# A change to a kernel

A Trainium2 kernel in raw Bass. Each change is traced through the code before it is run; then its result is given, and at the end why.

## The inputs

The reference program's inputs, by name, type and shape:

~~~text
x: float32 [2048, 128]
adj: float32 [2048, 2048]
L0_gnn_W: float32 [128, 128]
L0_gnn_bias: float32 [128]
L0_gnn_b: float32 [1]
L0_ffn_gate_w: float32 [128, 16]
L0_ffn_gate_b: float32 [16]
L0_ffn_w1: float32 [16, 128, 256]
L0_ffn_w2: float32 [16, 128, 256]
L0_ffn_w3: float32 [16, 256, 128]
L1_gnn_W1: float32 [64, 128]
L1_gnn_W2: float32 [64, 64]
L1_gnn_W3: float32 [64, 128]
L1_gnn_U1: float32 [2, 128, 128]
L1_gnn_U2: float32 [2, 128, 128]
L1_gnn_ln_g: float32 [128]
L1_gnn_ln_b: float32 [128]
L1_ffn_Wr: float32 [128, 8]
L1_ffn_br: float32 [8]
L1_ffn_W1: float32 [8, 128, 256]
L1_ffn_b1: float32 [8, 256]
L1_ffn_W2: float32 [8, 256, 128]
L1_ffn_b2: float32 [8, 128]
L1_ffn_gamma: float32 [128]
L1_ffn_beta: float32 [128]
~~~

## The kernel

This version passes the check below. Parts that the changes do not touch are left out, as marked.

~~~python
import math
from contextlib import ExitStack
import concourse.bass as bass
from concourse import mybir
ALU = mybir.AluOpType
ACT = mybir.ActivationFunctionType
F32 = mybir.dt.float32
BF16 = mybir.dt.bfloat16
I32 = mybir.dt.int32
U32 = mybir.dt.uint32
AX_X = mybir.AxisListType.X
P = 128
N = 2048
D = 128
NT = N // P
CH = 512
NC = N // CH
TPC = CH // P
LN_EPS = 1e-5
class Chain:
# ... lines 21 to 34 left out
    def leave(self, times):
        assert self.n == self.per, f"the loop's body marks {self.n}"
        self.base, self.n = 0, self.outer + times * self.per
def bcast(ap, shape):
    return ap.to_broadcast(shape)
def build(nc, x, adj, L0_gnn_W, L0_gnn_bias, L0_gnn_b, L0_ffn_gate_w, L0_ffn_gate_b, L0_ffn_w1,
# ... lines 41 to 43 left out
    with ExitStack() as ctx:
# ... lines 45 to 48 left out
        adjT = sb("adjT", [P, NT, N], BF16)
# ... lines 50 to 60 left out
        identb = sb("identb", [P, P], BF16)
# ... lines 62 to 67 left out
        bank = ctx.enter_context(nc.psum_tensor("bank", [P, 8, CH], F32))
# ... lines 69 to 81 left out
        def inv_root(ch, y_, v_, t_):
            ch.link(nc.vector.tensor_scalar(y_.bitcast(I32), v_.bitcast(I32), -0.5, MAGIC, ALU.mult, ALU.add))
            for _ in range(3):
# ... lines 85 to 105 left out
        PR = 2 * CH
# ... lines 107 to 110 left out
        slots_lo, e1, e2, pm, acc, yT, wraw, wT = carve(
            4 * CH * TPC // 2, 2 * PR, EB * PR, 4 * PR, PR, CH, D, D)
        slot = [v.bitcast(BF16).rearrange("p (s n) -> p s n", s=TPC) for v in
                [slots_lo[:, k * 2 * CH:(k + 1) * 2 * CH] for k in range(4)] +
                [w[:, k * 2 * CH:(k + 1) * 2 * CH] for w in (kk, qq) for k in range(2)]]
# ... lines 116 to 138 left out
        E, H = L0_ffn_w1.shape[0], L0_ffn_w1.shape[2]
        HC = H // P
        SB = 2 * P
        MB = (2 * N + E * (SB - 1)) // SB
# ... lines 143 to 150 left out
        xs, yb = (v.rearrange("p (k a d) -> p k a d", k=NB, a=2) for v in (xs, yb))
        xsT = xsT.rearrange("p (k n) -> p k n", k=2)
        sil, gb = (v.rearrange("p (k c n) -> p k c n", k=2, c=HC) for v in (sil, gb))
        small = sb("small", [P, P])
        parts = sb("parts", [P, 3, NT, D], BF16)
        room, at = parts[:, :, :, :].rearrange("p k t d -> p (k t d)").bitcast(F32), [0]
        def part(n):
            at[0] += n
            assert at[0] <= 3 * NT * D // 2
            return room[:, at[0] - n:at[0]]
        xgT, gatew, gateb, upper = part(CH), part(E), part(E), part(P)
        gl = part(NT * E).rearrange("p (t e) -> p t e", t=NT)
        m8 = part(NT * 8).rearrange("p (t e) -> p t e", t=NT)
        i8 = part(NT * 8).bitcast(U32).rearrange("p (t e) -> p t e", t=NT)
        idx = part(2 * NT).rearrange("p (k t) -> p k t", k=2)
        csum_done, tail_set, payload, dest_ready = (sem("b_" + v) for v in ("csum_done", "tail_set", "payload",
                                                                           "dest_ready"))
        oh = part(2 * TPC * E).rearrange("p (k t e) -> p k t e", k=2, t=TPC)
        ohs = part(NT * E).rearrange("p (t e) -> p t e", t=NT)
        cum = part((NT + 1) * E).rearrange("p (t e) -> p t e", t=NT + 1)
        slotno = part(TPC * E).rearrange("p (t e) -> p t e", t=TPC)
        posf = part(2 * NT).rearrange("p (k t) -> p k t", k=2)
        gsm = part(4 * NT).rearrange("p (k t) -> p k t", k=4)
        iotai, iotaf, first_row = part(MB).bitcast(I32), part(MB), part(E)
        tab = part(8 * E).rearrange("p (k e) -> p k e", k=8)
        rows_m = part(6 * MB).rearrange("p (k m) -> p k m", k=6)
        pos = part(2 * NT).bitcast(U32).rearrange("p (k t) -> p k t", k=2)
        block_e, block_at = part(MB).bitcast(I32), part(MB).bitcast(I32)
        tail_at = part(E).bitcast(I32)
        cmp_ = acc[:, 0:MB * E]
        cnt3 = yT[:, 0:E * MAXB].rearrange("p (e j) -> p e j", e=E)
        (TOK, E0, W0, DW) = range(D, W)
        xg = xa2[:, :, :].rearrange("p t d -> p (t d)")[:, 0:2 * TPC * W].rearrange("p (t d) -> p t d", t=2 * TPC)
        REG = N + SB
        xs_dram = nc.dram_tensor("xs_scratch", (E * REG + SB, W), F32).ap()
        ys_dram = nc.dram_tensor("ys_scratch", (2 * N + MB * SB, D), F32).ap()
        tail = hacc[:, :, :].rearrange("p t d -> p (t d)")[:, 0:2 * W]
        tail3 = tail.rearrange("p (a d) -> p a d", a=2)
        csum, glb = part(E), part(TPC * E).rearrange("p (t e) -> p t e", t=TPC)
        toki, tokf = part(NT).bitcast(I32), part(NT)
        trashi = part(2).bitcast(I32)
        dest = part(2 * MB).bitcast(U32).rearrange("p (m a) -> p m a", m=MB)
        k1, t1, dest0 = (part(4).rearrange("p (k a) -> p k a", k=2) for _ in range(3))
        w_ready = sem("b_w_ready")
        scattered = [sem(f"b_scattered{k}") for k in range(2)]
        wy = part(2 * NB).rearrange("p (k a) -> p k a", k=NB)
        def zero_rows(eng, at_):
            return eng.dma_start(xs_dram[at_, :].rearrange("(p a) d -> p (a d)", p=P), tail)
        def zero_tail(eng, e):
            at_ = eng.value_load(tail_at[0:1, e:e + 1], min_val=0, max_val=E * REG - SB)
            zero_rows(eng, bass.ds(at_, SB)).then_inc(zeroed, 16)
        (ld_g, ln_ready, xg_ready, xT_done, xT_out, gl_done, l21, e21, oh_ready, rank_done, pos_ready,
         block_ready, at_ready, tail_ready, rsum_done, rsum_out, rsum_in) = (sem("b_" + v) for v in (
             "ld_g", "ln_ready", "xg_ready", "xT_done", "xT_out", "gl_done", "l21", "e21", "oh_ready",
             "rank_done", "pos_ready", "block_ready", "at_ready", "tail_ready", "rsum_done", "rsum_out",
             "rsum_in"))
        b_ld, b_xld, b_st = ([sem(f"{v}{k}") for k in range(NB)] for v in ("b_ld", "b_xld", "b_st"))
        b_got = [sem(f"b_got{c}") for c in range(NC)]
        zeroed = sem("zeroed")
        (t_done, t_out, h_done, sil_done, g_ready, d_done, y_out, b_x) = (sem("b_" + v) for v in (
            "t_done", "t_out", "h_done", "sil_done", "g_ready", "d_done", "y_out", "x_done"))
        DA = L1_gnn_W1.shape[0]
        STEPS = L1_gnn_U1.shape[0]
        raws = big[:, 8192:8192 + 3 * P + 2 * STEPS * D]
        raw, raw1, raw2 = (raws[:, k * P:(k + 1) * P] for k in range(3))
        rawU = raws[:, 3 * P:].rearrange("p (k d) -> p k d", k=2 * STEPS)
        wkk = small
        wqq = sb("wqq", [P, 2 * DA])
        UT = sb("UT", [P, 2 * STEPS, D])
        lng = sb("lng", [P, D])
        negb = sb("negb", [P, P], BF16)
        c_ld, c_ldg, c_wt, c_wt_out, c_id = (sem("c_" + v) for v in ("ld", "ldg", "wt", "wt_out", "id"))
        def load_y(eng, k):
            for j in range(NB):
                eng.wait_ge(b_st[j], 32 * ((MB - 1 - j) // NB + 1))
            rows = ys_dram[k * N:(k + 1) * N, :].rearrange("(p t) d -> p t d", t=NT)
            for c in range(NC):
                ts = slice(c * TPC, (c + 1) * TPC)
                eng.dma_start(yg[:, k, ts, :], rows[:, ts, :]).then_inc(b_got[c], 16)
        def pair_of(jp, c):
# ... lines 231 to 236 stand in the diff
                for c in range(NC):
                    sp.dma_start(res[:, c * TPC:(c + 1) * TPC, :],
                                 x.rearrange("(t p) d -> p t d", p=P)[:, c * TPC:(c + 1) * TPC, :]).then_inc(ld_x[c], 16)
                sp.dma_start(wraw, L0_gnn_W).then_inc(ld_w, 16)
                sp.dma_start(biasb, bcast(L0_gnn_bias.rearrange("(a n) -> a n", a=1), [P, D])).then_inc(ld_bias, 16)
                sp.dma_start(gatew, L0_ffn_gate_w).then_inc(ld_g, 16)
                sp.dma_start(gateb, bcast(L0_ffn_gate_b.rearrange("(a n) -> a n", a=1), [P, E])).then_inc(ld_g, 16)
                def load(m):
                    k = m % NB
                    e = bass.ds(sp.value_load(block_e[0:1, m:m + 1], min_val=0, max_val=E - 1), 1)
                    if m >= NB:
                        sp.wait_ge(d_done, m - NB + 1)
                    sp.dma_start(wb1[:, k, :], L0_ffn_w1[e].rearrange("a p h -> (a p) h")).then_inc(b_ld[k], 16)
                    sp.dma_start(wb2[:, k, :], L0_ffn_w2[e].rearrange("a p h -> (a p) h")).then_inc(b_ld[k], 16)
                    sp.dma_start(wb3[:, k, :, :], L0_ffn_w3[e].rearrange("a (c p) d -> (a p) c d", p=P)
                                 ).then_inc(b_ld[k], 16)
                sp.wait_ge(tail_set, 1)
                sp.wait_ge(adj_ld[NS - 1], 16 * (NC * NC // NS))
                zero_rows(sp, slice(E * REG, E * REG + SB)).then_inc(zeroed, 16)
                sp.wait_ge(tail_ready, 1)
                for e in range(0, E, 2):
                    zero_tail(sp, e)
                sp.wait_ge(block_ready, 1)
                for m in range(MB):
                    load(m)
                def row(v):
                    return bcast(v.rearrange("(a n) -> a n", a=1), [P, D])
                sp.dma_start(raw[0:DA, :], L1_gnn_W3).then_inc(c_ld, 16)
                sp.dma_start(raw1[0:DA, :], L1_gnn_W1).then_inc(c_ld, 16)
                sp.dma_start(raw2[0:DA, 0:DA], L1_gnn_W2).then_inc(c_ld, 16)
                for n in range(STEPS):
                    sp.dma_start(rawU[:, n, :], L1_gnn_U1[n]).then_inc(c_ld, 16)
                    sp.dma_start(rawU[:, STEPS + n, :], L1_gnn_U2[n]).then_inc(c_ld, 16)
                sp.wait_ge(bias_in, NC)
                sp.dma_start(lnb[:, :], row(L1_gnn_ln_b)).then_inc(c_ldg, 16)
                sp.dma_start(lng[:, :], row(L1_gnn_ln_g)).then_inc(c_ldg, 16)
                load_y(sp, 0)
            @block.gpsimd
            def _(pool):
                def load(u):
                    c, q = divmod(u, NC)
                    if u >= NS:
                        pool.wait_ge(tr_done, 2 * (u - NS) + 2)
                    pool.dma_start(slot[u % NS], adj[c * CH:(c + 1) * CH, q * CH:(q + 1) * CH].rearrange(
                        "(s p) n -> p s n", p=P)).then_inc(adj_ld[u % NS], 16)
                load(0)
                ch = Chain(pool, ach_p)
                ch.mark(nc.gpsimd.memset(ident[:, :], 0.0))
                ch.link(nc.gpsimd.memset(identb[:, :], 0.0))
                for m in (ident, identb):
                    nc.gpsimd.affine_select(out=m[:, :], in_=m[:, :], compare_op=ALU.not_equal, fill=1.0, base=0,
                                            pattern=[[-1, P]], channel_multiplier=1).then_inc(consts, 1)
                nc.gpsimd.memset(ones[:, :], 1.0).then_inc(consts, 1)
                nc.gpsimd.memset(onesb[:, :], 1.0).then_inc(consts, 1)
                pool.wait_ge(ld_x[NC - 1], 16)
                for u in range(1, NS):
                    load(u)
                nc.gpsimd.iota(iotai, pattern=[[1, MB]], base=0, channel_multiplier=0).then_inc(consts, 1)
                nc.gpsimd.iota(toki, pattern=[[1, NT]], base=0, channel_multiplier=NT).then_inc(consts, 1)
                nc.gpsimd.iota(trashi, pattern=[[1, 2]], base=N, channel_multiplier=2).then_inc(consts, 1)
                nc.gpsimd.memset(tail, 0.0).then_inc(consts, 1)
                pool.wait_ge(consts, 4)
                nc.gpsimd.affine_select(out=upper, in_=ones[:, :], compare_op=ALU.is_gt, fill=0.0, base=0,
                                        pattern=[[1, P]], channel_multiplier=-1).then_inc(consts, 1)
                nc.gpsimd.memset(cum[:, 0, :], 0.0).then_inc(consts, 1)
                pool.wait_ge(ld_bias, 16)
                pool.wait_ge(wn_ready, NT)
                pool.wait_ge(xn_ready, NT)
                for c in range(NC):
                    ts = slice(c * TPC, (c + 1) * TPC)
                    nc.gpsimd.tensor_tensor(res[:, ts, :], res[:, ts, :], bcast(biasb.unsqueeze(1), [P, TPC, D]),
                                            ALU.add).then_inc(bias_in, 1)
                for u in range(NS, NC * NC):
                    load(u)
                for c in range(NC):
                    pool.wait_ge(pos_ready, c + 1)
                    pool.wait_ge(payload, c + 1)
                    pool.wait_ge(xg_ready, (c + 1) * TPC)
                    for t in range(c * TPC, (c + 1) * TPC):
                        for k in range(2):
# ... lines 317 to 320 left out
                nc.gpsimd.affine_select(out=negb[:, :], in_=negb[:, :], compare_op=ALU.not_equal, fill=-1.0, base=0,
                                        pattern=[[-1, P]], channel_multiplier=1).then_inc(c_id, 1)
                pool.wait_ge(rsum_done, NC)
                for t in range(NT):
                    d = adjT[:, t, t * P:(t + 1) * P]
                    nc.gpsimd.tensor_tensor(d, d, identb[:, :], ALU.add).then_inc(c_id, 1)
                for m in range(MB):
                    pool.wait_ge(y_out, 2 * m + 2)
# ... lines 329 to 333 left out
            def _(dve):
# ... lines 335 to 443 left out
                def take_wnT(c):
                    dve.wait_ge(wnT_done, c + 1)
                    nc.vector.tensor_copy(xnT[:, c * CH:(c + 1) * CH], bank[:, 5, :]).then_inc(wnT_out, 1)
# ... lines 447 to 499 left out
                cm = cmp_.rearrange("p (m e) -> p m e", m=MB)
                bm = [P, MB, E]
# ... lines 502 to 541 left out
                for m in range(MB):
# ... lines 543 to 548 left out
                    if m + 1 < MB:
# ... lines 550 to 554 left out
            def _(act):
# ... lines 556 to 583 left out
                nc.scalar.activation(xnT[:, 0:CH], bank[:, 5, :], ACT.Copy).then_inc(wnT_out, 1)
# ... lines 585 to 620 left out
                for c in range(NC):
                    act.wait_ge(rsum_done, c + 1)
                    nc.scalar.activation(kk[0:1, c * CH:(c + 1) * CH], bank[0:1, c, :], ACT.Copy
# ... lines 624 to 636 left out
                def take_y(m):
# ... lines 638 to 641 left out
                    for a in range(2):
                        nc.scalar.activation(yb[:, m % NB, a, :], bank[:, 6 + m % 2, a * P:(a + 1) * P], ACT.Copy,
                                             scale=wy[:, m % NB, a:a + 1]).then_inc(y_out, 1)
# ... lines 645 to 651 left out
                for m in range(MB):
                    if m + 1 < MB:
                        take_xT(m + 1)
                    if m and m + NB - 1 < MB:
# ... lines 656 to 663 left out
                take_y(MB - 1)
# ... lines 665 to 680 left out
            def _(pe):
# ... lines 682 to 689 left out
                def turn_adj(q):
# ... lines 691 to 694 left out
                    for k in range(2):
                        for s in range(TPC):
                            j = (2 * (q % 2) + k) * P
                            mm = nc.tensor.transpose(bankb[:, 6, (k * TPC + s) * P:(k * TPC + s + 1) * P],
                                                     slot[u % NS][:, s, j:j + P], identb[:, :])
                    mm.then_inc(tr_done, 1)
                def score(q):
# ... lines 702 to 706 left out
                    for k in range(2):
                        jt = 2 * p + k
                        mm = nc.tensor.matmul(bank[:, 2 * (q % 2) + k, :], xnT[:, jt * P:(jt + 1) * P],
                                              xnT[:, c * CH:(c + 1) * CH], start=True, stop=True)
                    mm.then_inc(s_done, 1)
                def gather(q):
# ... lines 713 to 720 left out
                    for k in range(2):
                        jt = 2 * p + k
                        mm = nc.tensor.matmul(bank[:, 4 + c % 2, :], xn[:, jt, :], pm[:, q % 4, k * CH:(k + 1) * CH],
                                              start=(jt == 0), stop=(jt == NT - 1))
                    mm.then_inc(pm_used, 1)
                def finish(c):
# ... lines 727 to 729 left out
                    for t in range(TPC):
                        for k in range(2):
                            mm = nc.tensor.matmul(bank[:, 7, t:t + 1], acc[:, k * CH + t * P:k * CH + (t + 1) * P],
# ... lines 733 to 779 left out
                    if q == 1:
                        turn_wn(3)
                    if q == 5:
                        pe.wait_ge(ld_g, 32)
                        pe.wait_ge(consts, 4)
                        nc.tensor.matmul(bank[:, 7, 0:E], ones[:, :], gatew, start=True, stop=True).then_inc(csum_done, 1)
                    if q == 3:
                        pe.wait_ge(ld_w, 16)
                        pe.wait_ge(wnT_out, NC)
                        nc.tensor.transpose(bank[:, 5, 0:D], wraw, ident[:, :]).then_inc(wT_done, 1)
                        pe.wait_ge(consts, 4)
                    if q + 2 < NQ:
                        turn_adj(q + 2)
                    gather(q)
                    if q + AHEAD < NQ:
                        score(q + AHEAD)
                    if c and p == 0:
                        finish(c - 1)
                    if c and p == 2:
                        turn_x(c - 1)
                    if c and p == 3:
                        gate_logits(c - 1)
                    if c and p == 5:
                        rank(c - 1)
                def add_rows(c):
                    for jt in range(NT):
                        mm = nc.tensor.matmul(bank[0:1, c, :], onesb[:, 0:1], adjT[:, jt, c * CH:(c + 1) * CH],
                                              start=(jt == 0), stop=(jt == NT - 1))
                    mm.then_inc(rsum_done, 1)
                finish(NC - 1)
                turn_x(NC - 1)
                gate_logits(NC - 1)
                add_rows(0)
                rank(NC - 1)
                for c in range(1, NC):
                    add_rows(c)
                def turn(m):
                    pe.wait_ge(b_xld[m % NB], 16 * (m // NB + 1))
                    if m >= 2:
                        pe.wait_ge(t_out, m - 1)
                    for a in range(2):
                        mm = nc.tensor.transpose(bank[:, m % 2, a * P:(a + 1) * P], xs[:, m % NB, a, 0:D], ident[:, :])
                    mm.then_inc(t_done, 1)
                def down(m):
                    pe.wait_ge(g_ready, m + 1)
                    if m >= 2:
                        pe.wait_ge(y_out, 2 * m - 2)
                    for a in range(2):
                        for c in range(HC):
                            mm = nc.tensor.matmul(bank[:, 6 + m % 2, a * P:(a + 1) * P],
                                                  gb[:, m % 2, c, a * P:(a + 1) * P], wb3[:, m % NB, c, :],
                                                  start=(c == 0), stop=(c == HC - 1))
                    mm.then_inc(d_done, 1)
                pe.wait_ge(rsum_out, NC)
                turn(0)
                for m in range(MB):
                    if m + 1 < MB:
                        turn(m + 1)
                    pe.wait_ge(t_out, m + 1)
                    pe.wait_ge(b_ld[m % NB], 48 * (m // NB + 1))
                    if m >= 2:
                        pe.wait_ge(g_ready, m - 1)
                    for w, b in ((wb1, 2), (wb2, 4)):
                        for c in range(HC):
                            mm = nc.tensor.matmul(bank[:, b + m % 2, c * SB:(c + 1) * SB], w[:, m % NB, c * P:(c + 1) * P],
                                                  xsT[:, m % 2, :], start=True, stop=True)
                    mm.then_inc(h_done, 1)
                    if m:
                        down(m - 1)
                down(MB - 1)
                pe.wait_ge(c_ld, 16 * (3 + 2 * STEPS))
                nc.tensor.transpose(bank[:, 4, 0:DA], raw[0:DA, :], ident[0:DA, 0:DA]).then_inc(c_wt, 1)
                nc.tensor.transpose(bank[0:DA, 5, 0:DA], raw2[0:DA, 0:DA], ident[0:DA, 0:DA]).then_inc(c_wt, 1)
                for k in range(2 * STEPS):
                    mm = nc.tensor.transpose(bank[:, 3, k * D:(k + 1) * D], rawU[:, k, :], ident[:, :])
                mm.then_inc(c_wt, 1)
                pe.wait_ge(c_wt_out, 2)
                nc.tensor.matmul(bank[:, 2, 0:DA], raw1[0:DA, :], raw2[0:DA, DA:2 * DA], start=True, stop=True
                                 ).then_inc(c_wt, 1)
                for t in range(NT):
# ... lines 860 to 865 stand in the diff
        GW = G * P
        NSEG = (8, 16)
        ROUNDS = (4, 5)
        EXACT = 40
        SLACK = 1e-6
        OCTAVE = 2.0 ** 23
        ONE = 127.0 * OCTAVE
        FIRST = -6.0
        SLOPE = 0.7
        REACH = 40.0
        assert STEPS == 2
        (prob, mk, MT) = carve(2 * G * N, G * N, NT * GW)
        prob = prob.rearrange("p (b s n) -> p b s n", b=2, s=G)
        mk = mk.rearrange("p (s n) -> p s n", s=G)
        ranks = MT[:, 0:N]
        MT = MT.rearrange("p (j i) -> p j i", j=NT)
        low = hacc[:, :, :].rearrange("p t d -> p (t d)")
        h = xn
        w_ = xnT[:, :].rearrange("p (t d) -> p t d", t=NT)
        I8 = mybir.dt.int8
        waste0 = mk[:, 0, :].bitcast(I8).rearrange("p (s k n) -> p s k n", s=G, k=2)
        waste1 = UT[:, :, :].rearrange("p k d -> p (k d)").bitcast(I8)
        def tries(g, s, k):
            return 4 + 8 * (g - 1) + 2 * (2 * k + s) if g else 2 * s + k
        tv = sb("tv", [P, G, 8 * max(ROUNDS)])
        cand = sb("cand", [P, 2, G, 64])
        cand1 = cand[:, :, :, :].rearrange("p b s n -> p (b s n)").rearrange("p (s n) -> p s n", s=G)
        top = sb("top", [P, G, 8 * max(ROUNDS)])
        cum = sb("cum", [P, G, 8 * max(ROUNDS)])
        rm8 = sb("rm8", [P, 8])
        rm16 = sb("rm16", [P, 16])
        negm = sb("negm", [P, 2, G])
        Z = sb("Z", [P, 2, G])
        st = sb("st", [P, 16, G])
        (T_, TB, F_, GE, Q_, FH, V_, SM, LO, HI, THETA, EX, EM, MH, DH) = range(15)
        bt = sb("bt", [P, 13, G])
        (B_R1, B_S1, B_R2, B_S2, B_T2, B_TB, B_TB1, B_TG, B_Y, B_B, B_C, B_U, B_V) = range(13)
        first = sb("first", [P, 1])
        fl = sb("fl", [P, 2 * G])
        eq8 = sb("eq8", [P, 2, G, 8])
        iota8 = sb("iota8", [P, 8])
        cand2 = sb("cand2", [P, G, 128])
        fsc = sb("fsc", [P, 2, G])
        rinv = sb("rinv", [P, NT])
        any4i = sb("any4i", [P, 2 * NG], I32)
        def S(k):
            return st[:, k, :]
        def S1(k, s):
            return st[:, k, s:s + 1]
        def names(prefix, *n):
            return [sem(prefix + "_" + x) for x in n]
        (c_xn, c_xn_a, c_xT, c_xT_v, c_xT_a, c_kk, c_kk_v, c_kk_a, c_qq, c_qq_v, c_qq_a, c_resb, cch_v) = names(
            "c", "xn", "xn_a", "xT", "xT_v", "xT_a", "kk", "kk_v", "kk_a", "qq", "qq_v", "qq_a", "resb", "ch_v")
        (l_done, nm_ready, p_ready, m_ready, f_ready, flags_up, flags_sum, tq_done, mt_out, pv_done, rx_done, rx_added,
         xa_out, ab_done, ab_part, ab_fin, w_done, sp_done, sp_part, tried, counted, c_ready, found, u_done, u_act,
         u_dve, add_done) = names(
            "c", "l_done", "nm_ready", "p_ready", "m_ready", "f_ready", "flags_up", "flags_sum", "tq_done", "mt_out",
            "pv_done", "rx_done", "rx_added", "xa_out", "ab_done", "ab_part", "ab_fin", "w_done", "sp_done", "sp_part",
            "tried", "counted", "c_ready", "found", "u_done", "u_act", "u_dve", "add_done")
        KB = ((4, 5, 6, 7), (0, 1, 2, 3))
        QB = ((0, 4, 5, 6), (0, 4, 5, 6))
        LAST = (3, 7)
        UB = (7, 5, 6)
        WB = (4, 6)
        WU = [7, 4, 7, 4, 7, 4, 4, 4]
        RXG = (4, 4, 5, 5, 6, 6, 7, 7)
        PV_FIRST = [k + 1 < RXG[k] + k % 2 for k in range(NG)]
        def ab_of(q):
            b = 4 + 2 * (q % 2)
            return bank[:, b:b + 2, :].rearrange("p b (t k d) -> p (b t) k d", t=2, k=STEPS)
        def rows4(v):
            return v.rearrange("p (t d) -> p t d", t=TPC)
        ED, HD = L1_ffn_W1.shape[0], L1_ffn_W1.shape[2]
        HCD = HD // P
        CAPACITY = float(math.ceil(N * 1.25 / ED))
        w1all = kk[:, 0:ED * HD].rearrange("p (e h) -> p e h", e=ED)
        w2all = qq[:, 0:ED * HCD * D].rearrange("p (e k) -> p e k", e=ED)
        b2all = hacc[:, 0:ED, :]
        gam, bet, dbr = hacc[:, ED, :], hacc[:, ED + 1, :], hacc[:, ED + 2, :]
        b1all = hacc[:, ED + 3, 0:ED * HCD].rearrange("p (e c) -> p e c", e=ED)
# ... lines 946 to 963 left out
        FIRST_TILES = (NG - 1) * G
        EARLY = 2 * TPC
        XS = [(0, 4), (4, 8), (8, 12), (12, FIRST_TILES), (FIRST_TILES, NT)]
# ... lines 967 to 969 left out
        def chunk_of(ap, c):
            return ap[:, c * CH:(c + 1) * CH]
        def tile_of(ap, t):
            return ap[:, t * P:(t + 1) * P]
        with nc.Block() as block:
            @block.sync
            def _(sp):
# ... lines 977 to 997 left out
            def _(pool):
# ... lines 999 to 1004 left out
                for q in range(NC):
                    ts = slice(q * TPC, (q + 1) * TPC)
                    hB = xa2[:, ts, :]
                    pool.wait_ge(ab_part, 3 * q + 3)
# ... lines 1009 to 1066 left out
                def norm_of(ts):
# ... lines 1068 to 1082 left out
                    for _ in range(3):
# ... lines 1084 to 1130 left out
            def _(dve):
# ... lines 1132 to 1245 left out
                def take_w(u):
                    dve.wait_ge(rx_done, u + 1)
                    dve.wait_ge(ab_part, 3 * NC)
# ... lines 1249 to 1444 left out
                nc.vector.tensor_copy(xnT[:, N - CH:N - GW], bank[:, LAST[0], 0:GW]).then_inc(c_xT_v, 1)
                dve.wait_ge(c_kk, n * NC + NC)
                nc.vector.tensor_copy(kk[:, N - CH:N - GW], bank[:, LAST[0], 0:GW]).then_inc(c_kk_v, 1)
# ... lines 1448 to 1512 left out
                dve.wait_ge(d_xT, len(XS) + 1)
# ... lines 1514 to 1578 left out
            def _(act):
# ... lines 1580 to 1634 left out
                def take_ab(q):
                    act.wait_ge(ab_done, q + 1)
                    nc.scalar.activation(hacc[:, q * TPC:(q + 1) * TPC, :], ab_of(q)[:, :, 0, :], ACT.Copy
                                         ).then_inc(ab_part, 1)
                    nc.scalar.activation(parts[:, 0, q * TPC:(q + 1) * TPC, :], ab_of(q)[:, :, 1, :], ACT.Copy
                                         ).then_inc(ab_part, 1)
                    nc.scalar.activation(xa2[:, q * TPC:(q + 1) * TPC, :], ab_of(q)[:, :, 1, :], ACT.Copy
                                         ).then_inc(ab_part, 1)
# ... lines 1643 to 1693 left out
                def take_h(i):
                    a, e = XS[i]
# ... lines 1696 to 1711 left out
                nc.scalar.activation(xnT[:, 3 * CH:], hacc[:, 3 * TPC:, :].rearrange("p t d -> p (t d)"), ACT.Copy
# ... lines 1713 to 1733 left out
                for i in range(2, len(XS)):
# ... lines 1735 to 1762 left out
            def _(pe):
# ... lines 1764 to 1782 left out
                def logits(n, g, s, ready=None, chunks=range(NC)):
# ... lines 1784 to 1786 left out
                    for c in chunks:
# ... lines 1788 to 1790 left out
                        nc.tensor.matmul(bank[:, c, :], qq[lo:lo + DA, (g * G + s) * P:(g * G + s + 1) * P],
                                         kk[lo:lo + DA, c * CH:(c + 1) * CH], start=True, stop=True
                                         ).then_inc(l_done, 1)
                def rx_tile(b, i, t):
                    for jt in range(NT):
                        for k in range(3):
                            mm = nc.tensor.matmul(bank[:, b, i * P:(i + 1) * P], adjT[:, jt, t * P:(t + 1) * P],
# ... lines 1798 to 1800 left out
                def rx_first(u):
                    if u == 0:
                        pe.wait_ge(c_id, NT + 1)
                        pe.wait_ge(ab_fin, NC)
                        pe.wait_ge(c_kk_a, 2 + 4)
                    elif u == 1:
                        pe.wait_ge(c_qq_v, 2 + 1)
                    elif u == 2:
                        pe.wait_ge(u_dve, NC)
                    else:
                        pe.wait_ge(w_done, G * (u - 1 if u < 6 else u) + 1)
                    for s in range(G):
                        mm = rx_tile(WU[u], s, G * u + s)
                    mm.then_inc(rx_done, 1)
                def rx(g):
                    if g:
                        pe.wait_ge(rx_added, G * g)
                    else:
                        pe.wait_ge(sp_part, 12)
                    for s in range(G):
                        mm = rx_tile(4, s, g * G + s)
                    mm.then_inc(rx_done, 1)
                def make_ab(q):
                    if q >= 2:
                        pe.wait_ge(ab_part, 3 * (q - 1))
                    if q == 2:
                        pe.wait_ge(c_qq_v, 2)
                        pe.wait_ge(c_qq_a, 2)
                    b = 4 + 2 * (q % 2)
                    for i in range(TPC):
                        o = (i % 2) * STEPS * D
                        mm = nc.tensor.matmul(bank[:, b + i // 2, o:o + STEPS * D], tile_of(xnT, q * TPC + i),
                                              UT[:, 0:STEPS, :].rearrange("p k d -> p (k d)"), start=True, stop=True)
                    mm.then_inc(ab_done, 1)
                def less_w(half, j):
                    if j == 0:
                        pe.wait_ge(w_done, NT + 1)
                        pe.wait_ge(mt_out, (NG + 2 + half) * 4 * G)
                    for i in range(2):
                        q = 2 * half + i
                        if j:
                            pe.wait_ge(sp_part, 6 * half + 2 * (j - 1) + i + 1)
                        mm = nc.tensor.matmul(bank[:, WB[i], :], ident[:, :],
                                              xnT[:, q * CH:(q + 1) * CH], start=True, stop=(j == 0))
                        for k in range(j):
                            mm = nc.tensor.matmul(bank[:, WB[i], :], negb[:, :],
                                                  parts[:, k, q * TPC:(q + 1) * TPC, :].rearrange("p t d -> p (t d)"),
                                                  start=False, stop=(k == j - 1))
                        mm.then_inc(sp_done, 1)
                def turn_mk(n, g, ks):
                    gg = n * NG + g
                    for k in ks:
                        s, q = divmod(k, 4)
                        if k == 0:
                            pe.wait_ge(m_ready, gg + 1)
                        if gg or k >= 2:
                            pe.wait_ge(mt_out, gg * 4 * G + k - 1)
                        for j in range(4):
                            jt = 4 * q + j
                            mm = nc.tensor.transpose(bank[:, 5 + q % 2, j * P:(j + 1) * P],
                                                     mk[:, s, jt * P:(jt + 1) * P], ident[:, :])
                        mm.then_inc(tq_done, 1)
                def pv(n, g, s):
                    gg = n * NG + g
                    pe.wait_ge(mt_out, gg * 4 * G + 4 * (s + 1))
                    if s == 0:
                        if n == 0 and g:
                            pe.wait_ge(xa_out, G * g)
                        if n and g == 0:
                            pe.wait_ge(w_done, G * 5 + 1)
                        if n and g:
                            pe.wait_ge(add_done, G * g)
                    src = xa2 if n else h
                    for jt in range(NT):
                        mm = nc.tensor.matmul(bank[:, 7, s * P:(s + 1) * P], MT[:, jt, s * P:(s + 1) * P],
                                              src[:, jt, :], start=(jt == 0), stop=(jt == NT - 1))
                    mm.then_inc(pv_done, 1)
                def flag_sum(gg):
                    pe.wait_ge(flags_up, 2 * (gg + 1))
                    pe.wait_ge(mt_out, gg * 4 * G)
                    if gg == NG:
# ... lines 1882 to 1887 stand in the diff
                    pe.wait_ge(c_xT_a if c % 2 else c_xT_v, c // 2 + 1)
                    make_kk(0, c)
                    if c == 0:
                        make_qq(0, c)
                def ready0(c):
                    if c == 0:
                        pe.wait_ge(c_qq_v, 1)
                    pe.wait_ge(c_kk_v if c % 2 else c_kk_a, c // 2 + 1)
                logits(0, 0, 0, ready0)
                make_ab(0)
                make_ab(1)
                logits(0, 0, 1)
                pe.wait_ge(ab_part, 6)
                for c in range(1, NC):
                    make_qq(0, c)
# ... lines 1903 to 1910 stand in the diff
                        logits(0, g + 1, 0)
                    else:
                        pe.wait_ge(p_ready, NG * G)
                        make_kk(1, 0)
                    turn_mk(0, g - 1, range(2, 4))
                    if g == NG - 1:
                        make_kk(1, 1)
                    turn_mk(0, g - 1, range(4, 8))
                    if g % 2 and g > 1:
                        turn_x(1, g // 2 - 1)
                    pv(0, g - 1, 0)
                    if g + 1 < NG:
                        logits(0, g + 1, 1)
                    else:
                        pe.wait_ge(c_xT_a, 2 + 3)
                        make_kk(1, 2)
                        pe.wait_ge(c_kk_a, 2 + 1)
                        make_qq(1, 0)
                    flag_sum(g)
                    pv(0, g - 1, 1)
                turn_mk(0, NG - 1, range(8))
                for s in range(G):
                    pv(0, NG - 1, s)
                def ready1(c):
                    if c == 0:
                        pe.wait_ge(c_qq_a, 2 + 1)
                    pe.wait_ge(c_kk_a, 2 + c + 1)
                    if c == 3:
                        pe.wait_ge(c_kk_v, 2 + 1)
                logits(1, 0, 0, ready1, range(NC - 1))
                pe.wait_ge(xa_out, NT)
                for i, b in enumerate(LAST):
                    for k in range(2):
                        t = NT - 4 + 2 * i + k
                        mm = nc.tensor.transpose(bank[:, b, k * P:(k + 1) * P], xa2[:, t, :], ident[:, :])
                    mm.then_inc(c_xT, 1)
                make_qq(1, 1)
                for i, b in enumerate(LAST):
                    pe.wait_ge(c_xT_a if i else c_xT_v, 2 + (4 if i else 1))
                    o = N - CH + i * GW
                    nc.tensor.matmul(bank[:, b, 0:GW], wkk[:, :], xnT[:, o:o + GW], start=True, stop=True
                                     ).then_inc(c_kk, 1)
                def u_quad(p):
                    for k in range(2):
                        j = 2 * p + k
                        if j < 3:
                            pe.wait_ge(c_qq_v, 2 + 1 + j)
                        elif k:
                            pe.wait_ge(u_dve, (j - 3) // 2 + 1)
                        else:
                            pe.wait_ge(u_act, (j - 3) // 2 + 1)
                        if j == 0:
                            pe.wait_ge(w_done, G)
                        for i in range(TPC):
                            mm = nc.tensor.matmul(bank[:, UB[j % 3], i * P:(i + 1) * P], tile_of(xnT, p * TPC + i),
                                                  UT[:, STEPS + k, :], start=True, stop=True)
                        mm.then_inc(u_done, 1)
                def turn_h(i):
                    a, e = XS[i]
                    if i == len(XS) - 1:
                        pe.wait_ge(add_done, NT)
                    for t in range(a, e):
                        if t < EARLY:
                            pe.wait_ge(d_xn_p, t + 1)
                        else:
                            pe.wait_ge(d_xn, t + 1 - EARLY)
                        mm = nc.tensor.transpose(bank[:, XB[i], (t - a) * P:(t - a + 1) * P], h[:, t, :], ident[:, :])
                    mm.then_inc(d_xT, 1)
                logits(1, 0, 0, ready1, range(NC - 1, NC))
                for c in range(2, NC):
                    make_qq(1, c)
                rx_first(0)
                logits(1, 0, 1)
                for p in range(2):
                    u_quad(p)
                logits(1, 1, 0)
                for p in range(2, NC):
                    u_quad(p)
                logits(1, 1, 1)
                rx_first(1)
                rx_first(2)
                rx_first(3)
                rx_first(4)
                logits(1, 2, 0)
                rx_first(5)
                flag_sum(NG)
                for g in range(1, NG + 1):
                    if g in (3, 4):
                        pe.wait_ge(sp_part, 6 * (g - 2))
                    turn_mk(1, g - 1, range(2))
                    if g + 1 < NG:
                        logits(1, g + 1, 1)
                    turn_mk(1, g - 1, range(2, 8))
                    if g == 1:
                        rx_first(6)
                    for k in range(0, NG, 2):
                        if RXG[k] == g:
                            rx(k)
                    pv(1, g - 1, 0)
                    if g + 2 < NG:
                        logits(1, g + 2, 0)
                    pv(1, g - 1, 1)
                    if g == 1:
                        rx_first(7)
                    if g in (2, 3):
                        for j in range(3):
                            less_w(g - 2, j)
                    for k in range(1, NG, 2):
                        if RXG[k] == g:
                            rx(k)
                    if g == NG - 1:
# ... lines 2022 to 2031 stand in the diff
                nc.tensor.matmul(bank[:, 0, 8:8 + ED], meanb, wr, start=True, stop=True).then_inc(d_xT, 1)
                def up(c):
                    for u in range(2 * HCD):
                        v = c * 2 * HCD + u
                        if v >= 4:
# ... lines 2037 to 2042 stand in the diff
                for c in range(NC):
                    if c + 1 < NC:
                        up(c + 1)
                    pe.wait_ge(d_hid, (c + 1) * 2 * HCD)
                    for t in range(TPC):
                        for u in range(2 * HCD):
                            mm = nc.tensor.matmul(bank[:, 4 + c, t * P:(t + 1) * P], hid[:, c % 2, u, t * P:(t + 1) * P],
                                                  dw2s[:, u // HCD, u % HCD, :], start=(u == 0), stop=(u == 2 * HCD - 1))
                    mm.then_inc(d_y, 1)
_INS = ("x", "adj", "L0_gnn_W", "L0_gnn_bias", "L0_gnn_b", "L0_ffn_gate_w", "L0_ffn_gate_b", "L0_ffn_w1", "L0_ffn_w2",
        "L0_ffn_w3", "L1_gnn_W1", "L1_gnn_W2", "L1_gnn_W3", "L1_gnn_U1", "L1_gnn_U2", "L1_gnn_ln_g", "L1_gnn_ln_b",
        "L1_ffn_Wr", "L1_ffn_br", "L1_ffn_W1", "L1_ffn_b1", "L1_ffn_W2", "L1_ffn_b2", "L1_ffn_gamma", "L1_ffn_beta")
def kernel(**inputs):
    import concourse.bacc as bacc
    import numpy as np
    from concourse.bass_utils import run_bass_kernel_spmd
    nc = bacc.Bacc("TRN2", target_bir_lowering=False, num_devices=1)
    arrays, args = {}, []
    for name in _INS:
        a = np.ascontiguousarray(inputs[name])
        arrays[f"in_{name}_dram"] = a
        args.append(nc.dram_tensor(f"in_{name}_dram", a.shape, mybir.dt.from_np(a.dtype), kind="ExternalInput").ap())
    out = nc.dram_tensor("out_dram", (N, D), F32, kind="ExternalOutput").ap()
    build(nc, *args, out)
    r = run_bass_kernel_spmd(nc, [arrays], core_ids=[0])
    return r.results[0]["out_dram"]
~~~

## The check

Each version is built for the chip and then run in the instruction-level simulator with its race detector on. The run must end, and the outputs must be finite and agree with the reference within bounds. A version can fail by a data race, a semaphore race, a deadlock, NaN or inf, wrong values, a read of memory that it has not written, or a refusal by the build. The simulator fills memory that was never written with NaN and refuses most reads of bytes that still belong to an earlier tile.

## Change 1, to the kernel above

~~~diff
--- before.py
+++ after.py
@@ -231,6 +231,9 @@
             return adjT[:, 2 * jp:2 * jp + 2, c * CH:(c + 1) * CH]
         def two(ap):
             return ap.rearrange("p (k n) -> p k n", k=2)
+        def keep_busy(b, times):
+            for _ in range(times):
+                nc.tensor.matmul(bank[:, b, :], identb[:, :], adjT[:, 0, 0:CH], start=True, stop=True)
         with nc.Block() as block:
             @block.sync
             def _(sp):
@@ -860,6 +863,8 @@
                     mm = nc.tensor.matmul(bank[:, 1, t:t + 1], kk[0:1, t * P:(t + 1) * P], ones[0:1, 0:1],
                                           start=True, stop=True)
                 mm.then_inc(rsum_done, 1)
+                pe.wait_ge(y_out, 2 * MB)
+                keep_busy(7, 18)
         TOP_P = 0.9
         G = 2
         NG = NT // G
@@ -1882,6 +1887,7 @@
                         pe.wait_ge(u_act, NC)
                     nc.tensor.matmul(bank[0:1, 5, 0:2 * G], ones[:, 0:1], fl[:, :], start=True, stop=True
                                      ).then_inc(flags_sum, 1)
+                keep_busy(7, 14)
                 for c in range(NC):
                     turn_x(0, c)
                 for c in range(NC):
@@ -1903,8 +1909,11 @@
                 logits(0, 1, 0)
                 make_ab(2)
                 make_ab(3)
+                pe.wait_ge(ab_part, 3 * 3)
+                keep_busy(4, 13)
                 logits(0, 1, 1)
                 flag_sum(0)
+                keep_busy(4, 12)
                 for g in range(1, NG):
                     turn_mk(0, g - 1, range(2))
                     if g + 1 < NG:
@@ -2022,10 +2031,13 @@
                         pe.wait_ge(p_ready, 2 * NG * G)
                         turn_h(0)
                         turn_h(1)
+                        keep_busy(2, 20)
                     if g < NG:
                         flag_sum(NG + g)
-                for i in range(2, len(XS)):
+                for i in range(2, len(XS) - 1):
                     turn_h(i)
+                keep_busy(6, 34)
+                turn_h(len(XS) - 1)
                 pe.wait_ge(d_xT_out, NC + 1)
                 pe.wait_ge(d_ld, 96)
                 pe.wait_ge(d_meanb, 1)
@@ -2037,6 +2049,7 @@
                             pe.wait_ge(d_hid, v - 3)
                         nc.tensor.matmul(bank[:, v % 4, :], dw1[:, u // HCD, (u % HCD) * P:(u % HCD + 1) * P],
                                          xnT[:, c * CH:(c + 1) * CH], start=True, stop=True).then_inc(d_h, 1)
+                keep_busy(6, 24)
                 pe.wait_ge(d_w1, 4)
                 up(0)
                 pe.wait_ge(d_w2, 2)
~~~

### Trace

1. The diff, hunk by hunk.
- Hunk 1 adds `keep_busy(b, times)`: matmuls of `identb` with `adjT[:, 0, 0:CH]` into `bank[:, b, :]`, with no increment.
- Hunk 2, end of PE's first block: a wait on `y_out` of `2 * MB`, then 18 into bank 7.
- Hunk 3, before `turn_x(0, c)`: 14 into bank 7.
- Hunk 4: a wait on `ab_part` of 9, 13 into bank 4, then 12 more after `flag_sum(0)`.
- Hunk 5: 20 into bank 2 after `turn_h(1)`. The last `turn_h` leaves its loop, and 34 into bank 6 precede it.
- Hunk 6: 24 into bank 6 before `up(0)`.

2. Is the matmul legal? `identb` is `[P, P]` BF16 and the `adjT` slice is `[128, 512]` BF16, both in SBUF. The output is `[128, 512]` F32, which is 2048 bytes. The Trainium skill's PSUM page limits one matmul output to one 2 KiB bank, and this fills one exactly. `start=True, stop=True` begins afresh, so stale accumulate bits play no part. Closed.

3. Are the operands written? `identb` is the operand of `turn_adj`, so PE has used it long before. `add_rows(c)` has read every `adjT[:, jt, ...]`, so tile 0, columns 0 to 511, is filled. No NaN enters, and no printed instruction reads a dummy result.

4. Is `adjT[:, 0, 0:512]` changed later? GpSimd waits `rsum_done, NC`, then for t=0 adds `identb` into `adjT[:, 0, 0:128]` and increments `c_id`. The new read overlaps those 128 columns. PE's printed wait for these adds, `pe.wait_ge(c_id, NT + 1)`, stands in `rx_first(0)`, later than hunks 2, 3 and 4. Is there another order? The adds precede GpSimd's loop `for m in range(MB): pool.wait_ge(y_out, 2 * m + 2)`, which sends out `yb`. ACT writes `yb[:, m % NB, a, :]`, so its write for block m has to follow the store for block m-NB. PE's wait of `2 * MB` includes ACT's last write, hence stores issued after all 16 adds. The ACT lines holding that wait are left out.

5. How strong is that chain? Issue of a store after an add is not completion of the add, and the GPSIMD page says completion gates what waits on the instruction's semaphore. The chain therefore gives program order through GpSimd and then a store's completion, not a direct wait on `c_id`. In time the t=0 add starts before `turn(0)` needs to finish, and a whole expert phase of MB blocks follows it. Values do not matter, since the product is discarded. Whether the detector takes GpSimd's order plus the store as sufficient is not decided by the printed lines. This remains the main possible data race.

6. Hunk 2, bank 7. `down(m)` writes `bank[:, 6 + m % 2, ...]` and ACT's `take_y` reads it with two increments per m. The total is 2*MB, so the new wait holds until every read of banks 6 and 7 has ended. Can it hang? `take_y(MB - 1)` needs the last `down`, already issued on PE ahead of the wait. GpSimd's stores depend on `y_out`, not on anything PE does afterwards. The intervening PE work writes banks 4, 5, 3, 2 and 1. No cycle appears, and bank 7 is free.

7. Hunk 3, bank 7 again. The last printed reader was the same `take_y`. Afterwards `make_kk(0, c)` uses `KB[0] = (4, 5, 6, 7)`, and its write of bank 7 stands later on PE. The skill's PSUM page says PE writes land in issue order. Lines 1764-1782 ahead of it are partly hidden, but no printed reader of bank 7 is open there.

8. Hunk 4, bank 4. `make_ab(q)` uses bank pair 4,5 for q = 0 and 2, and 6,7 for q = 1 and 3. `take_ab(q)` makes three ACT reads, each with `then_inc(ab_part, 1)`: q=0 gives 3, q=1 gives 6, q=2 gives 9. All increments are on the ACT queue, so 9 means q=2 has left bank 4. `make_qq(0, 1)` also used bank 4, but `make_ab(2)` waits `c_qq_v, 2` and `c_qq_a, 2`, so that was drained before.

9. Can the wait for 9 hang? It stands ahead of `logits(0, 1, 1)`. ACT must reach `take_ab(2)` without first needing that logits call. ACT's call order is in lines left out. `make_ab(2)` is issued already, so PE's side of the request is met. `flag_sum(0)` writes bank 5, where q=2 also lies, so `take_ab(2)` has to finish before `flag_sum(0)`; that bounds it only to one logits call later than the new wait. No cycle is shown, though this stays a second open risk.

10. The other 12 matmuls into bank 4. Between the two runs PE writes banks 0-3 and bank 5 only. `turn_mk` uses `5 + q % 2`, which is 5 or 6, and `pv` uses 7. The next printed bank 4 users are `make_qq(1, 1)` and `rx_first(1)`, both later writes on PE. Closed.

11. Hunk 5, bank 2. Just above stands `pe.wait_ge(p_ready, 2 * NG * G)`, so all the softmax groups are complete and the logits in banks 0 to 3 are consumed. `turn_h(0)` and `turn_h(1)` go to `XB[0]` and `XB[1]`; `XB` is defined in lines left out. A clash needs one of them to be 2, and nothing printed shows that. If a later `XB` entry is 2, its transpose follows in PE order.

12. Hunk 5, bank 6. In the last trip g = NG = 8, `turn_mk(1, 7, ...)` ends with q=3 in bank 6, and `pv(1, 7, 1)` waits `mt_out` for all eight copies. `less_w` with `WB[1] = 6` ends at g=3, and g=4 waits `sp_part` 12, its full count. Bank 6 is therefore drained, unless `XB[2]` or `XB[3]` is 6, which is hidden.

13. Does the split loop lose a tile? `XS` has five entries: i = 2, 3 in the loop, then i = 4 after the dummies. The same five `d_xT` increments occur in the same order, plus the router matmul. `turn_h(4)` still contains `pe.wait_ge(add_done, NT)` on i = 4, so the dummies fill time before that wait. Counts are unchanged.

14. Hunk 6, bank 6. PE has passed `pe.wait_ge(d_xT_out, NC + 1)`, which is 5, the number of `XS` entries, so the transposes are out. `up` writes `v % 4`, banks 0-3. The final `bank[:, 4 + c, ...]` reaches bank 6 at c=2, later on PE. Closed.

15. Is a semaphore count disturbed? `keep_busy` increments none, and both new waits use totals already reached: `y_out` has 2*MB and `ab_part` passes 9 on its way to 12. Each has monotone increments from ACT as printed. No semaphore race.

16. Weighing. Every printed bank user is drained before its bank is reused. The riskiest access is the read of `adjT[:, 0, 0:128]` ahead of the `c_id` wait. It is covered only through `pe.wait_ge(y_out, 2 * MB)` and the stores queued behind the adds. A race there is the first possible fault, and a hang at `ab_part` 9 the second. Neither follows from printed lines, so the forecast is a pass, with moderate confidence.

Verdict before the run: it passes the check (chance of passing: 62 in 100).

### Result

The version failed with a data race.

~~~text
RaceCondition: Single-core race (core 0)
READ(adjT) without proper synchronization with prior op WRITE(adjT) which is Pool instruction #72, but this READ is only synchronized with Pool instructions through #70.
Prior Instruction I-884 :  PL TensorTensor wait:S[b_rsum_done]>=4 out=[dt.bfloat16@adjT_set:[[32768, 128], [1, 128]]] in=[dt.bfloat16@adjT_set:[[32768, 128], [1, 128]], dt.bfloat16@identb_set:[[128, 128], [1, 128]]] op=AluOpType.add  update:S[c_id]++1
Current Instruction I-4984 :  PE Matmult wait:S[b_y_out]>=62 out=[dt.float32@bank_set+3584:[[4096, 128], [1, 512]]] in=[dt.bfloat16@adjT_set:[[32768, 128], [1, 512]], dt.bfloat16@identb_set:[[128, 128], [1, 128]]] start_tensor_calc=True stop_tensor_calc=True tile_size=(128, 128) tile_position=(0, 0) 
~~~

## Trying a fix

Step 5 named it. Pool instruction #72, `wait:S[b_rsum_done]>=4`, is the `adjT` diagonal add; `S[b_y_out]>=62` guards the PE read at bank offset 3584, bank 7, of hunk 2. That read needs `c_id` itself: one `affine_select` plus `NT` adds, so `NT + 1`.

~~~diff
--- before.py
+++ after.py
@@ -865,4 +865,5 @@
                 mm.then_inc(rsum_done, 1)
                 pe.wait_ge(y_out, 2 * MB)
+                pe.wait_ge(c_id, NT + 1)
                 keep_busy(7, 18)
         TOP_P = 0.9
~~~

The wait on `c_id` orders all sixteen diagonal adds before the first dummy read, and the later dummies on PE inherit it. The same total stands in `rx_first(0)`. GpSimd needs only `rsum_done` from the earlier `add_rows` calls, so no cycle appears. What remains is hidden: entries of `XB` equal to 2 or 6, ACT's order before `ab_part` 9, and any late reuse of `adjT`. These leave a moderate risk. Chance of passing: 70 in 100.

The patched version passed the check.

The run confirms that a direct wait on `c_id` cures the race with every added matmul kept; it was not run on a chip. The total also orders the fifteen adds the dummy does not touch. Reading `adjT[:, 0, CH:2 * CH]` would avoid the t=0 add's bytes; that was not tried. "GpSimd needs only `rsum_done`" is false: `pos_ready`, `payload` and `xg_ready` come first, though none needs the new wait.

## Why change 1 failed

A read that is to follow another engine's rewrite of the same bytes must be ordered after that write's completion, by a wait or an explicit drain that proves it, directly or through a chain that starts from there. Here the add signals its completion only through `c_id`. The Trainium skill's GPSIMD page gives the ground: completion gates what waits on that instruction's semaphore, and does not hold back the next Pool instruction. Before the change, `rx_first(0)` held that wait ahead of the first printed PE read after the adds.

On a chip, likely only the checker objects: the dummy's product has no printed reader, and later `start=True` matmuls overwrite bank 7. Not run.

The trace in hindsight. Step 16 went wrong, on ground that steps 4 and 5 laid. Step 4 found the exact pair and the later `pe.wait_ge(c_id, NT + 1)`, but then offered as another order "hence stores issued after all 16 adds", which speaks of issue alone. Step 5 correctly said that issue is not completion, then left the question open and leaned on elapsed time and a discarded product. Neither is an order. Step 16 then called the access "covered" by that chain.

The printed code gave good grounds to forecast the race, although a `c_id` wait in the lines left out could have closed the chain. The add increments only `c_id`, and the new wait names `y_out`.

The hang that step 9 kept open, at `ab_part` 9, does not occur in the patched version, which keeps that wait.

To carry over. When filler matmuls borrow a live buffer as operand, find every in-place writer of those bytes that the filler is to follow and require that the first read be ordered after that write's completion, by a wait that proves it, by an explicit drain of the writer whose increment, or a later one, the reader waits for, by a barrier that drains the writer, or through an engine that has made such a wait. A DMA that GpSimd issues later does not by itself show that an earlier GpSimd write has completed, and an unused result does not excuse the read from the race check.
